# Moving the last group's layer-norm statistics across a block boundary, and reordering the routing-weight store on the sync queue

A Trainium2 kernel in raw Bass, reviewed for correctness before it was run.

## The reference

~~~python
import numpy as np
import jax
import jax.numpy as jnp
def _softmax(x, axis=-1):
    return jax.nn.softmax(x, axis=axis)
def _gelu(x):
    return jax.nn.gelu(x, approximate=True)
def _silu(x):
    return jax.nn.silu(x)
def _sigmoid(x):
    return jax.nn.sigmoid(x)
def _layernorm(x, axis=-1, eps=1e-05):
    m = jnp.mean(x, axis=axis, keepdims=True)
    v = jnp.var(x, axis=axis, keepdims=True)
    return (x - m) / jnp.sqrt(v + eps)
def _scatter_add(tgt, idx, src, axis=0):
    return tgt.at[idx].add(src)
def _segment_sum(src, seg, n):
    return jax.ops.segment_sum(src, seg, n)
kernel_name = 'mk_metaformer_d2_conv_nhwc512_r4_d45907'
def setup_inputs(seed: int=0):
    np.random.seed(seed)
    _w = jnp.asarray
    def _rec_inputs():
        import jax
        import jax.numpy as jnp
        _gk = jax.random.key(seed)
        x = -9.26e-05 + 0.9999 * jax.random.normal(jax.random.fold_in(_gk, 1), (8, 24, 24, 128), jnp.float32)
        return x
    x = _rec_inputs()
    def _L0_conv_setup():
        import jax, jax.numpy as jnp
        import numpy as np
        DIM = 128
        HID = 16
        MAX_LEN = 24
        key = jax.random.key(seed)
        ks = jax.random.split(key, 10)
        B, S = (8, 24)
        x = jax.random.normal(ks[0], (B, S, S, DIM), dtype=jnp.float32)
        s_in = 1.0 / np.sqrt(DIM)
        s_hid = 1.0 / np.sqrt(HID)
        return {'x': x, 'wq_w': jax.random.normal(ks[1], (HID, DIM), jnp.float32) * s_in, 'wq_b': jax.random.normal(ks[2], (HID,), jnp.float32) * 0.01, 'wk_w': jax.random.normal(ks[3], (HID, DIM), jnp.float32) * s_in, 'wk_b': jax.random.normal(ks[4], (HID,), jnp.float32) * 0.01, 'wv_w': jax.random.normal(ks[5], (HID, DIM), jnp.float32) * s_in, 'wv_b': jax.random.normal(ks[6], (HID,), jnp.float32) * 0.01, 'out_w': jax.random.normal(ks[7], (DIM, HID), jnp.float32) * s_hid, 'out_b': jax.random.normal(ks[8], (DIM,), jnp.float32) * 0.01, 'w_bias_table': jax.random.normal(ks[9], (MAX_LEN, MAX_LEN), jnp.float32) * 0.1}
    _L0_conv_all = _L0_conv_setup()
    _L0_conv_in = {k: v for k, v in _L0_conv_all.items() if k in ('wq_w', 'wq_b', 'wk_w', 'wk_b', 'wv_w', 'wv_b', 'out_w', 'out_b', 'w_bias_table')}
    del _L0_conv_all
    def _L0_ffn_setup():
        import jax, jax.numpy as jnp
        import numpy as np
        B, T, D = (4, 256, 128)
        E, TOP_K, H = (8, 2, 64)
        key = jax.random.key(seed)
        ks = jax.random.split(key, 8)
        s = 0.02
        return {'x': jax.random.normal(ks[0], (B, T, D), dtype=jnp.float32), 'router': jax.random.normal(ks[1], (D, E), dtype=jnp.float32) * s, 'shared_gate': jax.random.normal(ks[2], (D, H), dtype=jnp.float32) * s, 'shared_up': jax.random.normal(ks[3], (D, H), dtype=jnp.float32) * s, 'shared_down': jax.random.normal(ks[4], (H, D), dtype=jnp.float32) * s, 'W_gate': jax.random.normal(ks[5], (E, D, H), dtype=jnp.float32) * s, 'W_up': jax.random.normal(ks[6], (E, D, H), dtype=jnp.float32) * s, 'W_down': jax.random.normal(ks[7], (E, H, D), dtype=jnp.float32) * s}
    _L0_ffn_all = _L0_ffn_setup()
    _L0_ffn_in = {k: v for k, v in _L0_ffn_all.items() if k in ('router', 'shared_gate', 'shared_up', 'shared_down', 'W_gate', 'W_up', 'W_down')}
    del _L0_ffn_all
    def _L1_conv_setup():
        import jax, jax.numpy as jnp
        import numpy as np
        key = jax.random.key(seed)
        k1, k2, k3, k4, k5 = jax.random.split(key, 5)
        B, H, W, C = (4, 16, 16, 128)
        ratio = 8
        d = C // ratio
        x = jax.random.normal(k1, (B, H, W, C), dtype=jnp.float32)
        Wq = jax.random.normal(k2, (C, d), dtype=jnp.float32) * np.sqrt(2.0 / C)
        Wk = jax.random.normal(k3, (C, d), dtype=jnp.float32) * np.sqrt(2.0 / C)
        Wv = jax.random.normal(k4, (C, C), dtype=jnp.float32) * np.sqrt(2.0 / C)
        gamma = jax.random.normal(k5, (1,), dtype=jnp.float32)
        return {'x': x, 'Wq': Wq, 'Wk': Wk, 'Wv': Wv, 'gamma': gamma}
    _L1_conv_all = _L1_conv_setup()
    _L1_conv_in = {k: v for k, v in _L1_conv_all.items() if k in ('Wq', 'Wk', 'Wv', 'gamma')}
    del _L1_conv_all
    def _L1_ffn_setup():
        import jax, jax.numpy as jnp
        import numpy as np
        CAPACITY_FACTOR = 1.2
        key = jax.random.key(seed)
        k1, k2, k3 = jax.random.split(key, 3)
        B, S, D, E = (8, 1024, 128, 16)
        x = jax.random.normal(k1, (B, S, D), dtype=jnp.float32)
        switch_w = jax.random.normal(k2, (E, D), dtype=jnp.float32) * 0.02
        switch_b = jnp.zeros((E,), dtype=jnp.float32)
        expert_w = jax.random.normal(k3, (E, D, D), dtype=jnp.float32) * 0.02
        expert_b = jnp.zeros((E, D), dtype=jnp.float32)
        return {'x': x, 'switch_w': switch_w, 'switch_b': switch_b, 'expert_w': expert_w, 'expert_b': expert_b}
    _L1_ffn_all = _L1_ffn_setup()
    _L1_ffn_in = {k: v for k, v in _L1_ffn_all.items() if k in ('switch_w', 'switch_b', 'expert_w', 'expert_b')}
    del _L1_ffn_all
    return {'x': x, 'L0_conv_wq_w': _L0_conv_in['wq_w'], 'L0_conv_wq_b': _L0_conv_in['wq_b'], 'L0_conv_wk_w': _L0_conv_in['wk_w'], 'L0_conv_wk_b': _L0_conv_in['wk_b'], 'L0_conv_wv_w': _L0_conv_in['wv_w'], 'L0_conv_wv_b': _L0_conv_in['wv_b'], 'L0_conv_out_w': _L0_conv_in['out_w'], 'L0_conv_out_b': _L0_conv_in['out_b'], 'L0_conv_w_bias_table': _L0_conv_in['w_bias_table'], 'L0_ffn_router': _L0_ffn_in['router'], 'L0_ffn_shared_gate': _L0_ffn_in['shared_gate'], 'L0_ffn_shared_up': _L0_ffn_in['shared_up'], 'L0_ffn_shared_down': _L0_ffn_in['shared_down'], 'L0_ffn_W_gate': _L0_ffn_in['W_gate'], 'L0_ffn_W_up': _L0_ffn_in['W_up'], 'L0_ffn_W_down': _L0_ffn_in['W_down'], 'L1_conv_Wq': _L1_conv_in['Wq'], 'L1_conv_Wk': _L1_conv_in['Wk'], 'L1_conv_Wv': _L1_conv_in['Wv'], 'L1_conv_gamma': _L1_conv_in['gamma'], 'L1_ffn_switch_w': _L1_ffn_in['switch_w'], 'L1_ffn_switch_b': _L1_ffn_in['switch_b'], 'L1_ffn_expert_w': _L1_ffn_in['expert_w'], 'L1_ffn_expert_b': _L1_ffn_in['expert_b']}
def reference(x, L0_conv_wq_w, L0_conv_wq_b, L0_conv_wk_w, L0_conv_wk_b, L0_conv_wv_w, L0_conv_wv_b, L0_conv_out_w, L0_conv_out_b, L0_conv_w_bias_table, L0_ffn_router, L0_ffn_shared_gate, L0_ffn_shared_up, L0_ffn_shared_down, L0_ffn_W_gate, L0_ffn_W_up, L0_ffn_W_down, L1_conv_Wq, L1_conv_Wk, L1_conv_Wv, L1_conv_gamma, L1_ffn_switch_w, L1_ffn_switch_b, L1_ffn_expert_w, L1_ffn_expert_b):
    import jax
    import jax.numpy as jnp
    def _L0_conv_ref(x, wq_w, wq_b, wk_w, wk_b, wv_w, wv_b, out_w, out_b, w_bias_table):
        import jax, jax.numpy as jnp
        import numpy as np
        DIM = 128
        HID = 16
        MAX_LEN = 24
        B, H, W, C = x.shape
        q = jnp.einsum('bhwc,dc->bhwd', x, wq_w) + wq_b
        k = jnp.einsum('bhwc,dc->bhwd', x, wk_w) + wk_b
        v = jnp.einsum('bhwc,dc->bhwd', x, wv_w) + wv_b
        w_bias = w_bias_table[:H, :W]
        max_k = jnp.max(k, axis=0, keepdims=True)
        exp_k = jnp.exp(k - max_k)
        exp_w_bias = jnp.exp(w_bias)
        num = jnp.einsum('iw,bhwd->bhid', exp_w_bias, exp_k * v)
        den = jnp.einsum('iw,bhwd->bhid', exp_w_bias, exp_k)
        y = jax.nn.sigmoid(q) * num / den
        return jnp.einsum('bhwd,cd->bhwc', y, out_w) + out_b
    def _L0_ffn_ref(x, router, shared_gate, shared_up, shared_down, W_gate, W_up, W_down):
        import jax, jax.numpy as jnp
        import numpy as np
        B, T, D = (4, 256, 128)
        E, TOP_K, H = (8, 2, 64)
        b, t, d = x.shape
        n = b * t
        x_flat = x.reshape(n, d)
        shared_out = jax.nn.silu(x_flat @ shared_gate) * (x_flat @ shared_up) @ shared_down
        probs = jax.nn.softmax(x_flat @ router, axis=-1)
        topk_scores, topk_idx = jax.lax.top_k(probs, TOP_K)
        combine = jnp.zeros((n, E), dtype=x.dtype)
        combine = combine.at[jnp.arange(n)[:, None], topk_idx].set(topk_scores)
        gate = jax.nn.silu(jnp.einsum('nd,edh->enh', x_flat, W_gate))
        up = jnp.einsum('nd,edh->enh', x_flat, W_up)
        y = jnp.einsum('enh,ehd->end', gate * up, W_down)
        routed_out = jnp.einsum('ne,end->nd', combine, y)
        return (shared_out + routed_out).reshape(b, t, d)
    def _L1_conv_ref(x, Wq, Wk, Wv, gamma):
        import jax, jax.numpy as jnp
        import numpy as np
        B, H, W, C = x.shape
        N = H * W
        q = jnp.einsum('bhwc,cd->bhwd', x, Wq).reshape(B, N, -1)
        k = jnp.einsum('bhwc,cd->bhwd', x, Wk).reshape(B, N, -1)
        v = jnp.einsum('bhwc,cd->bhwd', x, Wv).reshape(B, N, C)
        energy = jnp.einsum('bid,bjd->bij', k, q)
        attn = jax.nn.softmax(energy, axis=-1)
        out = jnp.einsum('bij,bjc->bic', attn, v)
        out = out.reshape(B, H, W, C)
        return gamma * out
    def _L1_ffn_ref(x, switch_w, switch_b, expert_w, expert_b):
        import jax, jax.numpy as jnp
        import numpy as np
        CAPACITY_FACTOR = 1.2
        B, S, D = x.shape
        E = switch_w.shape[0]
        N = B * S
        xf = x.reshape(N, D)
        logits = xf @ switch_w.T + switch_b
        probs = jax.nn.softmax(logits, axis=-1)
        route_probs = jnp.max(probs, axis=-1)
        routes = jnp.argmax(probs, axis=-1)
        oh = jax.nn.one_hot(routes, E, dtype=jnp.int32)
        pos = jnp.take_along_axis(jnp.cumsum(oh, axis=0), routes[:, None], axis=1)[:, 0] - 1
        capacity = int(CAPACITY_FACTOR * N / E)
        keep = pos < capacity
        buf = jnp.zeros((E, capacity, D), dtype=xf.dtype).at[routes, pos].set(xf)
        y = jnp.einsum('ecd,efd->ecf', buf, expert_w) + expert_b[:, None, :]
        gathered = y[routes, jnp.minimum(pos, capacity - 1)]
        out = jnp.where(keep[:, None], gathered, xf) * route_probs[:, None]
        return out.reshape(B, S, D)
    def _gn(v, G=32, eps=1e-05):
        B_, H_, W_, C_ = v.shape
        g = v.reshape(B_, H_, W_, G, C_ // G)
        m = jnp.mean(g, axis=(1, 2, 4), keepdims=True)
        s = jnp.var(g, axis=(1, 2, 4), keepdims=True)
        return ((g - m) / jnp.sqrt(s + eps)).reshape(v.shape)
    def _ln_c(v, eps=1e-06):
        m = jnp.mean(v, axis=-1, keepdims=True)
        s = jnp.var(v, axis=-1, keepdims=True)
        return (v - m) / jnp.sqrt(s + eps)
    def _ln_t(v, eps=1e-05):
        m = jnp.mean(v, axis=-1, keepdims=True)
        s = jnp.var(v, axis=-1, keepdims=True)
        return (v - m) / jnp.sqrt(s + eps)
    def _to_tokens(v):
        B_, H_, W_, C_ = v.shape
        return v.reshape(B_, H_ * W_, C_)
    def _from_tokens(t, like):
        return t.reshape(like.shape)
    x = x + _L0_conv_ref(_ln_c(x), L0_conv_wq_w, L0_conv_wq_b, L0_conv_wk_w, L0_conv_wk_b, L0_conv_wv_w, L0_conv_wv_b, L0_conv_out_w, L0_conv_out_b, L0_conv_w_bias_table)
    t = _to_tokens(x)
    t = t + _L0_ffn_ref(_ln_t(t), L0_ffn_router, L0_ffn_shared_gate, L0_ffn_shared_up, L0_ffn_shared_down, L0_ffn_W_gate, L0_ffn_W_up, L0_ffn_W_down)
    x = _from_tokens(t, x)
    x = x + _L1_conv_ref(_ln_c(x), L1_conv_Wq, L1_conv_Wk, L1_conv_Wv, L1_conv_gamma)
    t = _to_tokens(x)
    t = t + _L1_ffn_ref(_ln_t(t), L1_ffn_switch_w, L1_ffn_switch_b, L1_ffn_expert_w, L1_ffn_expert_b)
    x = _from_tokens(t, x)
    return x
_drawn_inputs = setup_inputs
def setup_inputs(seed=0):
    import zlib
    import numpy as np
    out = dict(_drawn_inputs(seed))
    spreads = {'L1_ffn_switch_b': (0.0, 0.27), 'L1_ffn_expert_b': (0.0, 2.0)}
    factors = {'L0_conv_wq_b': 8.0,
     'L0_conv_wk_b': 64.0,
     'L0_conv_wv_b': 4.797,
     'L0_ffn_router': 8.0,
     'L0_ffn_shared_gate': 4.161,
     'L0_ffn_shared_up': 4.079,
     'L0_ffn_shared_down': 4.108,
     'L0_ffn_W_gate': 8.0,
     'L0_ffn_W_up': 8.0,
     'L0_ffn_W_down': 8.0,
     'L1_ffn_expert_w': 4.413}
    for name, (base, spread) in spreads.items():
        noise = np.random.default_rng([zlib.crc32(name.encode()), seed]).standard_normal(out[name].shape)
        drawn = base * np.exp(spread * noise) if base else spread * noise
        out[name] = jnp.asarray(drawn.astype(out[name].dtype))
    for name, factor in factors.items():
        out[name] = (out[name] * factor).astype(out[name].dtype)
    return out
~~~

## The kernel before

This version passed the check below.

Parts that the change does not touch are left out, as marked.

~~~python
from contextlib import ExitStack
import concourse.bass as bass
from concourse import mybir
F32 = mybir.dt.float32
F32R = mybir.dt.float32r
BF16 = mybir.dt.bfloat16
I32 = mybir.dt.int32
ALU = mybir.AluOpType
ACT = mybir.ActivationFunctionType
AX = mybir.AxisListType
B, S, C = 8, 24, 128
SS = S * S
N = B * SS
P = 128
NT = N // P
HID = 16
G96 = 4 * S
T96 = SS // G96
E2, H2 = 8, 64
NB2 = E2 // 2 + 1
E1 = 16
CAP = int(1.2 * N / E1)
SR = P
SLOTS = E1 * 3 * SR
GT = 9
CH = 3 * P
HALF = SS // 2
NB_SS = -(-SS // P)
EPS_C, EPS_T = 1e-6, 1e-5
K_ID, K_TRI, K_ONE, K_DIAG, K_SEL, K_SGN, K_PRI, K_EB = 0, 128, 256, 384, 480, 992, 994, 1026
K_N = K_EB + 16
K_COLS = K_N + NT
class Steps:
    def __init__(self, eng, sem):
        self.eng, self.sem, self.base, self.n = eng, sem, 0, 0
# ... lines 36 to 46 left out
def metaformer_kernel(nc, A, out):
    ctx = ExitStack()
    with ctx:
        def sb(name, shape, dt=F32):
            return ctx.enter_context(nc.sbuf_tensor(name, shape, dt))
        early, early_sems = ExitStack(), []
        def sem(name):
            early_sems.append(early.enter_context(nc.semaphore(name)))
# ... lines 55 to 57 left out
        def late_sem(name):
            return ctx.enter_context(nc.semaphore(name))
        def late_sems(name, n=2):
            return [late_sem(f"{name}{j}") for j in range(n)]
        R = sb("R", [P, NT, C])
# ... lines 63 to 65 left out
        NG = NT // GT
        st_all = sb("st", [P, NG, GT, 6])
        sm_all = sb("sm", [P, NG, 6, GT])
        rstd_all = sb("rstd", [P, NG, GT])
        st, sm, rstd = ([a[:, g] for g in range(NG)] for a in (st_all, sm_all, rstd_all))
        xTf = [sb(f"xTf{p}", [P, CH]) for p in range(2)]
        wide0 = sb("wide0", [P, 2 * NB_SS * NB_SS * P])
# ... lines 73 to 75 left out
        psum = [ctx.enter_context(nc.psum_tensor(f"ps{j}", [P, 1024], F32)) for j in range(4)]
        bank = [psum[j // 2][:, (j % 2) * 512:(j % 2) * 512 + 512] for j in range(8)]
        slots = nc.dram_tensor("slots", [2 * SLOTS + N, C], F32, kind="Internal").ap()
        combine_w = nc.dram_tensor("combine_w", [E2, N], F32, kind="Internal").ap()
        def norm_stats(d, src, n, p, rows, eps, var_ok, mean=0.5):
            for t in range(n):
                ins = nc.vector.bn_stats(st[p][:rows, t, :], src[:, t, :])
            norm_moments(d, ins, n, p, rows, eps, var_ok, mean)
        def norm_moments(d, ins, n, p, rows, eps, var_ok, mean=0.5):
            moments(d, ins, st[p][:rows, 0:n, :], sm[p], n, rows, eps, var_ok, mean)
        def moments(d, ins, s, m, n, rows, eps, var_ok, mean):
            d.did(ins)
# ... lines 88 to 100 left out
        NORM_STEPS = 7
        def norm_rstd(n, p, rows, rstd_ok):
            nc.gpsimd.tensor_tensor(rstd[p][:rows, :n], sm[p][:rows, 5, :n], neg_half[:rows, :n],
                                    ALU.pow).then_inc(rstd_ok, 1)
# ... lines 105 to 125 left out
        W_QK, W_V = wcol, wcol + C
# ... lines 127 to 130 left out
        def lsb(name, shape, dt=F32):
            return local.enter_context(nc.sbuf_tensor(name, shape, dt))
# ... lines 133 to 135 left out
        xall = stage1.enter_context(nc.sbuf_tensor("xall", [G96, B * T96, C], F32))
        NB1 = B * T96
        st1 = stage1.enter_context(nc.sbuf_tensor("st1", [G96, NB1, 6], F32))
        sm1 = stage1.enter_context(nc.sbuf_tensor("sm1", [G96, 4, NB1], F32))
        rstd1 = stage1.enter_context(nc.sbuf_tensor("rstd1", [G96, NB1], F32))
        half1 = stage1.enter_context(nc.sbuf_tensor("half1", [G96, 2 * T96], F32))
        scaled = [stage1.enter_context(nc.sbuf_tensor(f"scaled{j}", [G96, T96 * 3 * HID], F32)) for j in range(2)]
        centre = stage1.enter_context(nc.sbuf_tensor("centre", [P, P], F32))
        wc = stage1.enter_context(nc.sbuf_tensor("wc", [C, 3 * HID], F32))
        xaT = [wide0[:, p * SS:(p + 1) * SS] for p in range(2)]
        KB = (4, 5, 6)
# ... lines 147 to 154 left out
        with nc.Block() as block:
# ... lines 156 to 174 left out
            @block.gpsimd
            def _(pool):
                nc.gpsimd.memset(wo[:], 0.0).then_inc(wo0, 1)
                nc.gpsimd.memset(neg_half[:], -0.5).then_inc(msk, 1)
                nc.gpsimd.memset(half1[:], -0.5).then_inc(msk, 1)
                nc.gpsimd.memset(wide0[0:33, 2 * SS:N], 1.0).then_inc(msk, 1)
                pool.wait_ge(msk, 3)
                def add_bias(b):
                    pool.wait_ge(scl_ok, b + 1)
                    nc.gpsimd.tensor_tensor(kvq[:, b], scaled[b % 2][:].rearrange("p (t d) -> p t d", t=T96),
                                            bkvq[:].rearrange("p (t d) -> p t d", t=T96), ALU.add).then_inc(kvq_ok, 1)
                for i in range(B // 2):
                    at = slice(2 * T96 * i, 2 * T96 * (i + 1))
                    pool.wait_ge(var_ok, i + 1)
                    nc.gpsimd.tensor_tensor(rstd1[:, at], sm1[:, 3, at], half1[:], ALU.pow).then_inc(rstd_ok, 1)
                    if i == 0:
                        pool.wait_ge(ldb, 16)
                    else:
                        add_bias(2 * i - 2)
# ... lines 194 to 197 left out
            def _(dve):
                d = Steps(dve, dve1)
                def variances(i):
                    for b in (2 * i, 2 * i + 1):
                        dve.wait_ge(xa_in[b], 16)
                        for t in range(T96 * b, T96 * (b + 1)):
                            ins = nc.vector.bn_stats(st1[:, t, :], xall[:, t, :])
                    d.did(ins)
                    d.wait()
# ... lines 207 to 286 left out
        TD = T96 * HID
# ... lines 288 to 297 left out
        TOK = (6, 7, 0, 1)
# ... lines 299 to 303 left out
        def half(a, h):
            return a[:, 4 * h:4 * h + 4].rearrange("p b (t d) -> p b t d", t=T96)
        var3, rs3, dve3, nm3 = (sem(n) for n in "var3 rs3 dve3 nm3".split())
        xn3 = sems("xn3")
        nmr3 = [lsb(f"nmr3_{g}", [P, GT]) for g in range(2)]
        with nc.Block() as block:
            @block.vector
            def _(dve):
                d = Steps(dve, dve2)
                f = Steps(dve, dve3)
                def stats3(n):
                    dve.wait_ge(tok_ok, n + 1)
                    for t in range(3 * n, 3 * n + 3):
                        ins = nc.vector.bn_stats(st[t // GT][:, t % GT, :], R[:, t, :])
                    if n % 3 == 2:
                        norm_moments(f, ins, GT, n // 3, P, EPS_T, var3, mean=-0.5 if n < 6 else 0.5)
                d.did(nc.vector.tensor_reduce(kx[:], kv4[:, :, :, 0, :].rearrange("p b t d -> p t d b"), AX.X, ALU.max))
                d.wait()
# ... lines 322 to 330 left out
                                        konst[:G96, K_DIAG:K_DIAG + G96].rearrange("p (k i) -> p k i", k=4),
                                        tabT[:].unsqueeze(1).to_broadcast([G96, 4, S]), ALU.mult).then_inc(wmix, 1)
                for h in range(2):
                    dve.wait_ge(eks, h + 1)
                    nc.vector.tensor_tensor(half(ekv, h), half(ek, h), kv4[:, 4 * h:4 * h + 4, :, 1, :],
                                            ALU.mult).then_inc(ekvs, 1)
                for h in range(2):
                    m = mt[:, 2 * h:2 * h + 2]
                    dve.wait_ge(qTs, h + 1)
                    d.did(nc.vector.tensor_tensor(m[:, 1], bank[3 * h][:TD, :CH], m[:, 0], ALU.mult))
                    d.wait()
                    d.did(nc.vector.reciprocal(m[:, 0], m[:, 1]))
                    d.wait()
                    nc.vector.tensor_tensor(y[h][:], bank[3 * h + 1][:TD, :CH], m[:, 0], ALU.mult).then_inc(y_ok, 1)
                dve.wait_ge(split_h, 1)
                dve.wait_ge(ldr, 16)
                nc.vector.tensor_tensor(gu_w[1][:], wstage[:], gu_w[0][:].bitcast(F32), ALU.subtract)
                for i in range(2):
                    for j in range(NT // 6):
                        n = NT // 6 * i + j
                        dve.wait_ge(tok_ps, n + 1)
                        nc.vector.tensor_tensor(R[:, 3 * n:3 * n + 3, :], R[:, 3 * n:3 * n + 3, :],
                                                bank[TOK[n % len(TOK)]][:, :CH].rearrange("p (t c) -> p t c", c=C),
                                                ALU.add).then_inc(tok_ok, 1)
                        if n:
                            stats3(n - 1)
                stats3(NT // 3 - 1)
            @block.scalar
            def _(act):
                act.wait_ge(ldt, 64)
                nc.scalar.activation(tabT[:], tabT[:], ACT.Exp).then_inc(tab, 1)
                nc.scalar.activation(btd(eq), kv4[:, :, :, 2, :], ACT.Exp, scale=-1.0).then_inc(eqs, 1)
                for h in range(2):
                    act.wait_ge(ksub, h + 1)
                    nc.scalar.activation(ek[:, 4 * h:4 * h + 4], ek[:, 4 * h:4 * h + 4], ACT.Exp).then_inc(eks, 1)
                for h in range(2):
                    act.wait_ge(mix_ps, h + 1)
                    nc.scalar.activation(mt[:, 2 * h], bank[3 * h + 2][:TD, :CH], ACT.Copy).then_inc(qTs, 1)
                act.wait_ge(ones2, 1)
                for h in range(2):
                    act.wait_ge(y_ok, h + 1)
                    for t in range(1, T96, 2):
                        to = ytok[0:HID, :].rearrange("d (b t n) -> d b t n", b=B, t=T96)
                        act.dma_start(to[:, 4 * h:4 * h + 4, t, :],
                                      y[h][t * HID:(t + 1) * HID, :].rearrange("d (b n) -> d b n", b=4)
                                      ).then_inc(y_in[h], 16)
                    if h == 0:
                        act.wait_ge(lds, 16)
                        nc.scalar.activation(gu_w[0][:], wstage[:], ACT.Copy).then_inc(split_h, 1)
                for g in range(2):
                    act.wait_ge(nm3, g + 1)
                    for t in range(GT):
                        ins = nc.scalar.activation(xn[g][:, t, :], R[:, GT * g + t, :], ACT.Identity,
                                                   bias=nmr3[g][:, t:t + 1], scale=rstd[g][:, t:t + 1])
                        if t % 3 == 2:
                            ins.then_inc(xn3[g], 1)
            @block.gpsimd
            def _(pool):
                nc.gpsimd.memset(ytok[:, :2 * SS], 1.0).then_inc(ones2, 1)
                for g in range(NG):
                    pool.wait_ge(var3, g + 1)
                    norm_rstd(GT, g, P, rs3)
                    if g < 2:
                        pool.wait_ge(rs3, g + 1)
                        nc.gpsimd.tensor_tensor(nmr3[g][:], sm[g][:, 4, :], rstd[g][:], ALU.mult).then_inc(nm3, 1)
            @block.sync
            def _(sp):
                sp.dma_start(wd[:, 0:NB2 - 1, :], A["wd"].rearrange("(k p) c -> p k c", p=P)).then_inc(ld2, 16)
                sp.dma_start(wd[0:H2, NB2 - 1, :], A["wd_s"]).then_inc(ld2, 16)
                sp.dma_start(rt2[:], A["rt2"]).then_inc(ld2, 16)
                sp.wait_ge(ones2, 1)
                for h in range(2):
                    sp.wait_ge(y_ok, h + 1)
                    for t in range(0, T96, 2):
                        to = ytok[0:HID, :].rearrange("d (b t n) -> d b t n", b=B, t=T96)
                        sp.dma_start(to[:, 4 * h:4 * h + 4, t, :],
                                     y[h][t * HID:(t + 1) * HID, :].rearrange("d (b n) -> d b n", b=4)
                                     ).then_inc(y_in[h], 16)
                sp.dma_start(rt1[:], A["rt1"]).then_inc(ld2, 16)
                sp.dma_start(rb1[:], A["rb1"].rearrange("(o e) -> o e", o=1).to_broadcast([P, E1])).then_inc(ld2, 16)
                sp.dma_start(gam[:], A["gam"].rearrange("(o e) -> o e", o=1).to_broadcast([P, 1])).then_inc(ld2, 16)
                sp.dma_start(ew[:], A["ew"]).then_inc(ld2, 16)
                sp.dma_start(eb[:], A["eb"].rearrange("(o e) c -> o e c", o=1).to_broadcast([P, E1, C])).then_inc(ld2, 16)
                sp.dma_start(ebr[:], A["eb"]).then_inc(ld2, 16)
                sp.wait_ge(ld2, 16 * LOADS2)
            @block.tensor
            def _(pe):
# ... lines 418 to 428 left out
                for h in range(2):
                    pe.wait_ge(y_in[h], 16 * T96)
                    for j in range(NT // 6):
                        n = NT // 6 * h + j
                        if n >= len(TOK):
                            pe.wait_ge(tok_ok, n - len(TOK) + 1)
# ... lines 435 to 439 left out
        local.close()
        TRIPS3 = NG // 2
        BEFORE = 2
        var5, rs5, xn5, dve5, k0 = (late_sem(n) for n in "var5 rs5 xn5 dve5 k0".split())
        V = [sb(f"V{p}", [P, NB_SS, C + 1]) for p in range(2)]
        Q = [sb(f"Q{p}", [97, NB_SS * P], F32R) for p in range(3)]
        K = [sb(f"K{p}", [97, NB_SS * P], F32R) for p in range(3)]
        carry = sb("carry", [P, 2, E1])
        lg2 = sb("lg2", [P, NT, E2])
        mx = [sb(f"mx{p}", [P, NB_SS - 1 + P]) for p in range(2)]
        pt_tiles = [wide0[:, p * NB_SS * NB_SS * P:(p + 1) * NB_SS * NB_SS * P].rearrange("j (k i) -> j k i", k=NB_SS)
# ... lines 451 to 454 left out
        NXE = 9
# ... lines 456 to 465 left out
        wz3 = late_sem("wz3")
        cs, cin, cin0 = late_sems("cs", 3), late_sems("cin"), late_sem("cin_first")
        cT = lsb("cT", [E2, N])
        CB = [0, 1, 4, 5, 6, 7]
        TB = 4
        TH = NT // 2
        EARLY = TH // TB
        d8, ex8 = ([a[:, h * TH:(h + 1) * TH] for h in range(2)] for a in (
            lsb("d8", [P, NT, E2]), lsb("ex8", [P, NT, E2])))
        weights = lsb("weights", [P, NT, E2])
        w8 = [lsb(f"w8_{k}", [P, TH, E2]) for k in range(3)]
        col = [lsb(f"col{k}", [P, TH]) for k in range(2)]
# ... lines 478 to 499 left out
            d.wait()
            first_max(d, lg, w8[1], w8[2], col[1])
            d.did(nc.vector.tensor_tensor(w8[0][:], w8[0][:], w8[1][:], ALU.add))
        def weigh(d, h):
            d.eng.wait_ge(ex3, h + 1)
            d.did(nc.vector.tensor_reduce(col[0][:], ex8[h], AX.X, ALU.add))
            d.wait()
            d.did(nc.vector.reciprocal(col[1][:], col[0][:]))
            d.did(nc.vector.tensor_tensor(w8[1][:], w8[0][:], ex8[h], ALU.mult))
            d.wait()
            nc.vector.tensor_tensor(weights[:, h * TH:(h + 1) * TH], w8[1][:], wide(col[1]),
                                    ALU.mult).then_inc(spl3, 1)
        cB = [pt_tiles[0][:, 0:E2 // 2, 0:CH], pt_tiles[1][:, 0:E2 // 2, P:P + CH]]
        def spread(sp, c, first=0, done=None):
            at = slice(CH * c, CH * (c + 1))
            by_half = combine_w[:, at].rearrange("(k two) n -> two k n", two=2)
            end = E2 // 2 if done is None else first + 1
            for half in range(2):
                sp.dma_start(cB[c % 2][H2 * half:H2 * (half + 1), first:end],
                             by_half[half:half + 1, first:end].to_broadcast([H2, end - first, CH])
                             ).then_inc(cin[c % 2] if done is None else done, 16)
        WB = (0, 4, 5, 6) + (4,) * (NT // TB - EARLY)
        def store_weights(sp, first, end, done):
            at = slice(first * TB * P, end * TB * P)
            sp.wait_ge(cH3, end)
            sp.dma_start(combine_w[:, at], cT[:, at]).then_inc(done, 16)
        def router_gpsimd():
            nc.gpsimd.memset(wd[H2:P, NB2 - 1, :], 0.0).then_inc(wz3, 1)
        def router_vector(dve):
            def apply(g):
                dve.wait_ge(rs3, g + 1)
                dve.wait_ge(tr3, 3 * (g - 1))
                for t in range(GT):
                    ins = nc.vector.tensor_scalar(xn[g % 2][:, t, :], R[:, GT * g + t, :], sm[g][:, 4, t:t + 1],
                                                  rstd[g][:, t:t + 1], ALU.subtract, ALU.mult)
                    if t % 3 == 2:
                        ins.then_inc(xn3[g % 2], 1)
            def low_halves3(g):
                for u in range(3 * g, 3 * g + 3):
                    dve.wait_ge(xt3, u + 1)
                    at = slice(CH * u, CH * (u + 1))
                    nc.vector.tensor_tensor(xTL[:, at], bank[CB[u % 6]][:, :CH], xTH[:, at].bitcast(F32),
                                            ALU.subtract).then_inc(xl3, 1)
            def keep_logits(g):
                u = 3 * g + 2
                dve.wait_ge(lm3[u % 2], u // 2 + 1)
                nc.vector.tensor_copy(lg2[:, GT * g:GT * (g + 1), :],
                                      bank[2 + g % 2][:, :GT * E2].rearrange("p (t e) -> p t e", e=E2)
                                      ).then_inc(lg3[g % 2], 1)
            low_halves3(0)
            apply(2)
            low_halves3(1)
            keep_logits(0)
            apply(3)
            keep_logits(1)
            dve.wait_ge(lg3[1], 1)
            d = Steps(dve, dve3b)
            choose(d, 0)
            weigh(d, 0)
            for g in range(2, NG):
                low_halves3(g)
                keep_logits(g)
            dve.wait_ge(lg3[1], 2)
            choose(d, 1)
            return d
        def weights_copy(act, b):
            act.wait_ge(cps3, b + 1)
            nc.scalar.activation(cT[:, b * TB * P:(b + 1) * TB * P], bank[WB[b]][:E2, :], ACT.Copy).then_inc(cH3, 1)
        def router_scalar(act):
            for i in range(TRIPS3):
                for u in range(6):
                    q, n = u % 2, 3 * i + u // 2
                    if (i, u) == (1, 2):
                        act.wait_ge(sl3, 1)
                        nc.scalar.activation(ex8[0], d8[0], ACT.Exp).then_inc(ex3, 1)
                    act.wait_ge(tr3, 6 * i + u + 1)
# ... lines 576 to 580 left out
                    if (i, u) == (1, 4):
                        weights_copy(act, 0)
            for b in range(1, EARLY):
                weights_copy(act, b)
            act.wait_ge(sl3, 2)
            nc.scalar.activation(ex8[1], d8[1], ACT.Exp).then_inc(ex3, 1)
            nc.scalar.activation(once[0:1, 0:1], konst[0:1, K_ID:K_ID + 1], ACT.Silu)
        def weights_transposed(b):
            for t in range(TB):
                last = nc.tensor.transpose(bank[WB[b]][:E2, t * P:(t + 1) * P], weights[:, b * TB + t, :], ident)
            last.then_inc(cps3, 1)
        def router_tensor(pe):
# ... lines 593 to 618 left out
            pe.wait_ge(xl3, CHUNKS - 1)
            for b in range(1, EARLY):
                weights_transposed(b)
            pe.wait_ge(xl3, CHUNKS)
# ... lines 623 to 636 left out
        GN = GT * P
        ZFILLS = SLOTS // (SR * 12) + NT // 12
        CHUNKS = N // CH
        UNITS = CHUNKS * NB2
        LAG = 3
# ... lines 642 to 649 left out
        STATS_AT, RSTD_AT, NORM_AT = (20, 37), (25, 42), (28, 46)
        FIRST_T, FIRST_QK = (32, 34, 36), (38, 40, 42, 44)
        FIRST_E = ((46, 4), (47, 7), (48, 4), (50, 4), (52, 4), (52, 7), (54, 4), (56, 4), (57, 7), (58, 4))
        JB = [(k * P, min(P, SS - k * P)) for k in range(NB_SS)]
# ... lines 654 to 657 left out
        FILLS, QK_FILLS = 27, 15
        LATE_W = (4, 6, 8, 10, 12)
        def rows_to(sp, n):
            q = n % 3
            sp.dma_start(Q[q][0:64, :SS].bitcast(F32), sQK[n % 2][0:64, :].bitcast(F32)).then_inc(qk_in[n % 2], 16)
            sp.dma_start(K[q][0:64, :SS].bitcast(F32), sQK[n % 2][64:128, :].bitcast(F32)).then_inc(qk_in[n % 2], 16)
        def moe_gpsimd(pool):
                z = Steps(pool, k0)
                firsts = [(K[q][:], 0.0) for q in range(3)] + [(Q[q][64:97, :], 0.0) for q in range(3)]
                firsts += [(Q[q][r:r + 1, :], -1.0) for q in range(3) for r in (64, 96)]
# ... lines 668 to 673 left out
                for u in range(UNITS):
# ... lines 675 to 677 left out
                    if u == 0:
                        pool.wait_ge(cin0, 32)
                    else:
                        pool.wait_ge(cin[c % 2], 32 * (c // 2 + 1))
                    pool.wait_ge(s_ok, u + 1)
                    if v >= 2:
                        pool.wait_ge(h_ok, pair_unit(v - 2) + 1)
                    nc.gpsimd.tensor_tensor(t4[v % 2], cB[c % 2][:, u % NB2, :], s4[u % 2], ALU.mult).then_inc(t_ok, 1)
                    if v == 8:
                        nc.gpsimd.memset(zrow, 0.0).then_inc(z4, 1)
                    elif u in RSTD_AT:
                        g = RSTD_AT.index(u)
                        pool.wait_ge(var5, g + 1)
                        norm_rstd(GT, g, P, rs5)
                    elif v > 8 and z.n < len(firsts) and u - 1 not in RSTD_AT:
                        ap, value = firsts[z.n]
                        pool.wait_ge(t_ok, v + 1)
                        z.did(nc.gpsimd.memset(ap.bitcast(F32), value))
                        z.wait()
                assert z.n == len(firsts) == FILLS
                z.wait()
        def moe_sync(sp):
                store_weights(sp, 0, 1, cs[0])
                sp.wait_ge(cs[0], 16)
                spread(sp, 0, 0, cin0)
                spread(sp, 0, 1)
                store_weights(sp, 1, EARLY, cs[1])
                sp.wait_ge(cs[1], 16)
                spread(sp, 1)
                sp.wait_ge(t_ok, NB2 - 1)
                spread(sp, 2)
                store_weights(sp, EARLY, NT // TB, cs[2])
                sp.wait_ge(t_ok, 2 * (NB2 - 1))
                spread(sp, 3)
                sp.wait_ge(cs[2], 16)
                sp.wait_ge(z4, 1)
                for c in range(4, CHUNKS):
                    sp.wait_ge(t_ok, (NB2 - 1) * (c - 1))
                    spread(sp, c)
                    if c in (CHUNKS - 3, CHUNKS - 2):
                        n = c - CHUNKS + 3
                        sp.wait_ge(k0, QK_FILLS)
                        sp.wait_ge(sth, 2 * (n + 1))
                        rows_to(sp, n)
                    for k in range(4 * (c - 4), min(4 * (c - 3), SLOTS // (SR * 12))):
                        sp.dma_start(slots[k * SR * 12:(k + 1) * SR * 12, :].rearrange("(p t) c -> p t c", t=12),
                                     zrow[:SR]).then_inc(zf4, 16)
                    if c - 8 in range(NT // 12):
                        first = SLOTS + (c - 8) * P * 12
                        sp.dma_start(slots[first:first + P * 12, :].rearrange("(p t) c -> p t c", t=12),
                                     zrow).then_inc(zf4, 16)
                sp.wait_ge(zf4, 16 * ZFILLS)
                for done in early_sems:
                    sp.sem_clear(done)
        def moe_tensor(pe):
                def product3(o, w, at):
                    nc.tensor.matmul(o, gu_w[0][:, w], xTH[:, at], start=True, stop=False)
                    nc.tensor.matmul(o, gu_w[0][:, w], xTL[:, at], start=False, stop=False)
                    return nc.tensor.matmul(o, gu_w[1][:, w], xTH[:, at], start=False, stop=True)
                def feed(u):
                    c, k = divmod(u, NB2)
# ... lines 739 to 800 left out
                for u in range(UNITS + LAG):
# ... lines 802 to 808 left out
                    if u in LATE_W:
                        b = EARLY + LATE_W.index(u)
                        pe.wait_ge(spl3, 2)
                        pe.wait_ge(cH3, b)
# ... lines 813 to 822 left out
        def moe_scalar(act):
# ... lines 824 to 838 left out
                for u in range(UNITS + LAG + 1):
                    if u + 1 < UNITS:
                        silu(u + 1)
                    if u in LATE_W:
                        weights_copy(act, EARLY + LATE_W.index(u))
                    if u + 1 == UNITS:
                        nc.scalar.activation(once[0:1, 1:2], konst[0:1, K_ID:K_ID + 1], ACT.Exp)
# ... lines 846 to 861 left out
        def moe_vector(dve, d3):
# ... lines 863 to 878 left out
                def stats(g, part):
                    if part == 0:
                        dve.wait_ge(R_ok, 3 * (g + 1))
                    for t in range(3 * part, 3 * part + 3):
                        ins = nc.vector.bn_stats(st[g][:, t, :], R[:, GT * g + t, :])
                    if part == 2:
                        norm_moments(f, ins, GT, g, P, EPS_C, var5)
                def normalised(g, part):
                    if part == 0:
# ... lines 888 to 907 left out
                def first_maxima():
# ... lines 909 to 912 left out
                    nc.vector.tensor_reduce(mx[0][:m, NB_SS - 1:NB_SS], half_mx[:m, NB_SS - 1, :], AX.X,
                                            ALU.max).then_inc(mx0, 1)
                f = Steps(dve, dve5)
                for u in range(UNITS + 1):
                    if u < UNITS:
# ... lines 918 to 941 left out
        PT = pt_tiles
        PT_AT = [0, P - SS % P]
        SPLIT = 5
        gidx = sb("gidx", [P, NT], I32)
        prob = sb("prob", [P, NT])
        local = ExitStack()
        ctx.callback(local.close)
# ... lines 949 to 967 left out
        NBANK = 4
        TR_AT, YE_AT = (2, 3), (4, 5)
        ROUTED = NG - 1
        DENSE0 = GT * ROUTED
        GROUP = ((0, 9), (9, 18), (18, 31), (31, 36))
        FIRST2 = GROUP[2][0]
        TAIL = ((18, 21), (21, 24), (24, 27), (27, 31), (31, 34), (34, 36))
        TAIL_AT = (2, 3, 2, 3, 2, 3)
        SETS = ((27, 28), (29, 30), (31, 32), (33, 34, 35))
        STEPS = [(k, q) for k in range(len(SETS)) for q in range(4)]
# ... lines 978 to 989 left out
        NYE = 6
# ... lines 991 to 1024 left out
        def ahead(n):
            g, chunks = ((n + 3) // 2, (0, 1)) if n % 2 else ((n + 2) // 2, (2,))
            return (g, chunks) if 0 <= g < NG else (None, ())
        def behind(n, lag):
            g = (n - lag) // 2
            return g if (n - lag) % 2 == 0 and 0 <= g < NG else None
        def xn_buffer(g):
            return xn[g % 2] if g < NG - 1 else wide0[:, :GT * C].rearrange("p (t c) -> p t c", c=C)
        def l_bank(g, c):
            return bank[2] if (g, c) == (1, 2) else bank[4 + c % 2]
        def router_in(g, c):
            return xTf[(3 * g + c) % 2]
        def group_size(g):
            return GROUP[g][1] - GROUP[g][0]
        def route(what, g):
            a = routing[what][g]
            return a[:, :, :group_size(g)] if what == "cm" else a[:, :group_size(g), :]
        def tail_xn(t):
            return xn[0][:, t - FIRST2, :] if t < DENSE0 else wide0[:, (t - DENSE0) * C:(t - DENSE0 + 1) * C]
        def tail_xT(c):
            first, end = TAIL[c]
            return xTf[c % 2][:] if first < DENSE0 else xTd[:, (first - DENSE0) * P:(end - DENSE0) * P]
        def per_expert(c, n=GT):
            return c.unsqueeze(2).to_broadcast([P, n, E1])
        with nc.Block() as block:
            @block.gpsimd
            def _(pool):
                router_gpsimd()
                moe_gpsimd(pool)
                for g in range(BEFORE, NG):
                    p = g % 2
                    pool.wait_ge(var5, g + 1)
                    pool.wait_ge(xn5, g - 1)
                    norm_rstd(GT, p, P, rs5)
                    pool.wait_ge(rs5, g + 1)
                    pool.wait_ge(t_ps, 3 * (g - 1))
                    for t in range(GT):
                        ins = nc.gpsimd.tensor_scalar(xn[p][:, t, :], R[:, GT * g + t, :], sm[p][:, 4, t:t + 1],
                                                      rstd[p][:, t:t + 1], ALU.subtract, ALU.mult)
                    ins.then_inc(xn5, 1)
                def scatter(g, ts):
                    if ts[0] == 0:
                        pool.wait_ge(sx6, g + 1)
                    for t in ts:
                        nc.gpsimd.indirect_dma_start(
                            slots, bass.IndirectOffsetOnAxis(sidx[g % 2][:, t:t + 1], 0),
                            xn_buffer(g)[:, t, :], None).then_inc(sc6[g % 2], 16)
                def rstd6(g):
                    p = g % 2
                    pool.wait_ge(var6, g + 1)
                    norm_rstd(GT, p, P, rs6)
                    pool.wait_ge(rs6, 2 * g + 1)
                    nc.gpsimd.tensor_tensor(nmr[p][:], sm[p][:, 4, :], rstd[p][:], ALU.mult).then_inc(rs6, 1)
                def rstd_tail(g):
                    n, at = group_size(g), slice(GROUP[g][0] - FIRST2, GROUP[g][1] - FIRST2)
                    pool.wait_ge(var6, g + 1)
                    nc.gpsimd.tensor_tensor(rstdT[:, at], smT[g - 2][:, 5, :], neg_half[:, :n], ALU.pow).then_inc(rs6, 1)
                    pool.wait_ge(rs6, 2 * g + 1)
                    nc.gpsimd.tensor_tensor(nmrT[:, at], smT[g - 2][:, 4, :], rstdT[:, at], ALU.mult).then_inc(rs6, 1)
                pool.wait_ge(zf4, 16 * ZFILLS)
                rstd6(0)
                rstd6(1)
# ... lines 1087 to 1091 left out
                scatter(2, range(GT))
                pool.wait_ge(pv, NB_SS * B)
                for j in range(NYE):
                    pool.wait_ge(st7[j], 16 * len(range(j, E1, NYE)))
                for t in range(GT * ROUTED):
                    nc.gpsimd.indirect_dma_start(
# ... lines 1098 to 1100 left out
            def _(sp):
# ... lines 1102 to 1126 left out
                for part in range(1, 5):
                    put_part(part)
                put_dense(31, NT, 2)
                for part in range(5, ROUTED * 3):
                    put_part(part)
                sp.wait_ge(o8, 16 * (ROUTED * 3 + 2))
            @block.vector
            def _(dve):
                d = Steps(dve, dve5)
                o_step = Steps(dve, rr5)
                r = Steps(dve, r6)
                def maximum(n, k):
                    m = JB[k][1]
# ... lines 1140 to 1237 left out
                def place_index(g):
# ... lines 1239 to 1243 left out
                    r.wait()
                    trash = konst[:, K_N:K_N + NT][:, at]
                    r.did(nc.vector.tensor_tensor(c[:, 6, :n], c[:, 6, :n], trash, ALU.subtract))
                    r.wait()
# ... lines 1248 to 1256 left out
                def weigh_dense(g):
# ... lines 1258 to 1269 left out
                    nc.vector.tensor_tensor(drop_w[:, at], prob[:, first:GROUP[g][1]], c[:, 7, k:],
                                            ALU.subtract).then_inc(dw9, 1)
                d.base = BEFORE * NORM_STEPS
                residual = moe_vector(dve, router_vector(dve))
                low_row(0)
                low_halves(-1)
                for n in range(B):
                    stats = n + 2 if n in (0, 1) else behind(n, 3)
                    for k in range(NB_SS):
# ... lines 1279 to 1284 left out
                        if stats is not None and k < 3:
# ... lines 1286 to 1291 left out
                            for t in range(3 * k, 3 * k + 3):
                                to = st[stats % 2][:, t, :] if stats < 2 or n < 2 else stT[:, t, :]
                                ins = nc.vector.bn_stats(to, R[:, GT * stats + t, :])
                        if k == 2 and behind(n, 5) is not None:
                            add_bias(behind(n, 5), 0)
# ... lines 1297 to 1313 left out
                    if stats is not None and n < B - 1:
                        norm_moments(d, ins, GT, stats % 2, P, EPS_C if n in (0, 1) else EPS_T,
                                     var5 if n in (0, 1) else var6, mean=0.5 if n in (0, 1) else -0.5)
                    if 0 <= n + 1 < B:
# ... lines 1318 to 1323 left out
                def stats_tail(first, end):
                    for t in range(first, end):
                        ins = nc.vector.bn_stats(stT[:, t - FIRST2, :], R[:, t, :])
                    return ins
                def moments_tail(g, ins):
                    first, end = GROUP[g]
                    moments(d, ins, stT[:, first - FIRST2:end - FIRST2, :], smT[g - 2], end - first, P, EPS_T, var6, -0.5)
                dve.wait_ge(o_ok, NB_SS * (B - 1))
                moments_tail(2, stats_tail(DENSE0, GROUP[2][1]))
# ... lines 1333 to 1421 left out
                add_expert_bias(31, 35, 4, 2, last=False)
                add_expert_bias(35, NT, 5, 2)
                for part in range(5, ROUTED * 3):
                    combine(part)
# ... lines 1426 to 1546 left out
            def _(pe):
# ... lines 1548 to 1797 left out
                weights_across(31, 35, 4, done=False)
                weights_across(35, NT, 5)
                dense(12)
                pe.wait_ge(wc9, 2)
                expert_bias(31, 35, 4, done=False)
                expert_bias(35, NT, 5)
                for j in range(13, 16):
                    dense(j)
        local.close()
def constants():
# ... lines 1808 to 1822 left out
    k[:, K_EB:K_EB + E1] = np.arange(E1) * 3 * SR
    k[:, K_N:K_N + NT] = SLOTS + np.arange(NT)[None, :] * P + row[:, None]
    return k
def lay_out(inputs):
# ... lines 1827 to 1830 left out
    qk = [np.tile(g["L1_conv_Wq"], (1, 4)), np.tile(g["L1_conv_Wk"], (1, 4))]
    return {
# ... lines 1833 to 1835 left out
        "bkvq": np.tile(np.concatenate([g[f"L0_conv_w{n}_b"] for n in "kvq"]), T96)[None],
# ... lines 1837 to 1849 left out
def kernel(**inputs):
# ... lines 1851 to 1855 left out
    A = {n[3:]: nc.dram_tensor(n, a.shape, mybir.dt.from_np(a.dtype), kind="ExternalInput").ap()
         for n, a in arrays.items()}
    out = nc.dram_tensor("out", (B, S, S, C), F32, kind="ExternalOutput").ap()
# ... lines 1859 to 1862 left out
~~~

## The change

The vector engine finished the token stage with the statistics of the last three tiles and the moments of group 3, which held up the barrier although the router needs that group last. The change moves this work, and the matching power operation on GpSimd, to the start of the next block, where it overlaps the router's first transposes and matmuls. On the sync queue, the store of the late half of the routing weights now follows the spread of chunk 3. That spread therefore no longer waits for weights it does not read.

~~~diff
--- before.py
+++ after.py
@@ -353,9 +353,8 @@
                                                 bank[TOK[n % len(TOK)]][:, :CH].rearrange("p (t c) -> p t c", c=C),
                                                 ALU.add).then_inc(tok_ok, 1)
                         if n:
                             stats3(n - 1)
-                stats3(NT // 3 - 1)
             @block.scalar
             def _(act):
                 act.wait_ge(ldt, 64)
                 nc.scalar.activation(tabT[:], tabT[:], ACT.Exp).then_inc(tab, 1)
@@ -386,9 +385,9 @@
                             ins.then_inc(xn3[g], 1)
             @block.gpsimd
             def _(pool):
                 nc.gpsimd.memset(ytok[:, :2 * SS], 1.0).then_inc(ones2, 1)
-                for g in range(NG):
+                for g in range(NG - 1):
                     pool.wait_ge(var3, g + 1)
                     norm_rstd(GT, g, P, rs3)
                     if g < 2:
                         pool.wait_ge(rs3, g + 1)
@@ -522,10 +521,12 @@
         def store_weights(sp, first, end, done):
             at = slice(first * TB * P, end * TB * P)
             sp.wait_ge(cH3, end)
             sp.dma_start(combine_w[:, at], cT[:, at]).then_inc(done, 16)
-        def router_gpsimd():
+        def router_gpsimd(pool):
             nc.gpsimd.memset(wd[H2:P, NB2 - 1, :], 0.0).then_inc(wz3, 1)
+            pool.wait_ge(var3, NG)
+            norm_rstd(GT, NG - 1, P, rs3)
         def router_vector(dve):
             def apply(g):
                 dve.wait_ge(rs3, g + 1)
                 dve.wait_ge(tr3, 3 * (g - 1))
@@ -545,8 +546,13 @@
                 dve.wait_ge(lm3[u % 2], u // 2 + 1)
                 nc.vector.tensor_copy(lg2[:, GT * g:GT * (g + 1), :],
                                       bank[2 + g % 2][:, :GT * E2].rearrange("p (t e) -> p t e", e=E2)
                                       ).then_inc(lg3[g % 2], 1)
+            f = Steps(dve, dve3)
+            f.n = (NG - 1) * NORM_STEPS
+            for t in range(GT - 3, GT):
+                ins = nc.vector.bn_stats(st[NG - 1][:, t, :], R[:, GT * (NG - 1) + t, :])
+            norm_moments(f, ins, GT, NG - 1, P, EPS_T, var3)
             low_halves3(0)
             apply(2)
             low_halves3(1)
             keep_logits(0)
@@ -705,11 +711,11 @@
                 sp.wait_ge(cs[1], 16)
                 spread(sp, 1)
                 sp.wait_ge(t_ok, NB2 - 1)
                 spread(sp, 2)
-                store_weights(sp, EARLY, NT // TB, cs[2])
                 sp.wait_ge(t_ok, 2 * (NB2 - 1))
                 spread(sp, 3)
+                store_weights(sp, EARLY, NT // TB, cs[2])
                 sp.wait_ge(cs[2], 16)
                 sp.wait_ge(z4, 1)
                 for c in range(4, CHUNKS):
                     sp.wait_ge(t_ok, (NB2 - 1) * (c - 1))
@@ -1048,9 +1054,9 @@
             return c.unsqueeze(2).to_broadcast([P, n, E1])
         with nc.Block() as block:
             @block.gpsimd
             def _(pool):
-                router_gpsimd()
+                router_gpsimd(pool)
                 moe_gpsimd(pool)
                 for g in range(BEFORE, NG):
                     p = g % 2
                     pool.wait_ge(var5, g + 1)
~~~

## The check

The check is the build for the chip, then a run in the instruction-level simulator with its race detector on. The run must end, and the outputs must be finite and agree with the reference within bounds. The ways it can end:

A. it passes
B. a data race: two accesses to the same memory (SBUF, PSUM or DRAM) that nothing orders, a PSUM bank conflict among them
C. a semaphore race: a wait that different increments can meet, or an increment or clear that is not ordered with a wait and can change what the wait sees
D. deadlock or hang: instructions wait on each other for ever, whether the build finds the cycle, the simulator stops, or the run times out
E. NaN or inf turns up in an output or on the way
F. wrong values: finite, but they differ from the reference by more than the check allows
G. a read of memory that was never written or still holds another tile's data, or an access out of bounds
H. the build refuses the kernel: no space, an operand or instruction that the hardware rules do not allow, or a check of the builder such as low-precision accumulation
I. the chip stops the program with an error

## The review, before the run

The numbers are NT = 36, GT = 9, NG = 4, NORM_STEPS = 7, NB2 = 5, EARLY = 4, CH = 384.

**Tiles covered.** In the token block `if n: stats3(n - 1)` now runs stats3 for 0 to 10, which is tiles 0 to 32 and the moments of groups 0, 1 and 2. The new loop `for t in range(GT - 3, GT)` writes `st[3][:, 6..8]` from `R[:, 33..35]`. The old call used mean 0.5 for n = 11, and that is the default now used. No tile is lost or doubled.

**R and st across the boundary.** This place deserves the least trust. The deleted `dve.wait_ge(tok_ok, 12)` ordered the last add into R before its `bn_stats`. Now only the end of the Block does, and it also covers the unsignalled `bn_stats` of tiles 27 to 32. The Trainium skill's Vector engine page says a same-engine read after write needs more than program order, so the barrier must include completion. The existing code already appears to rely on that. `kx` and `btd(eq)` read `kv4` at the start of the token block with no wait on `kvq_ok`, although GpSimd wrote it in an earlier block. Closed, short of seeing the barrier code.

**dve3 counts.** Three groups at seven steps leave `dve3` at 21, and `f.n = (NG - 1) * NORM_STEPS` is 21. The first wait is for 22. The factor 7 is confirmed by `d.base = BEFORE * NORM_STEPS`, which already continues `dve5` after two `norm_moments` calls.

**var3 and rs3.** The GpSimd loop over `range(NG - 1)` waits for var3 at 1, 2 and 3, all reached in the token block. `pool.wait_ge(var3, NG)` needs the fourth, which DVE issues before any cross-engine wait of its own in the new block. GpSimd then raises rs3 to 4. `apply(2)` waits for 3 and `apply(3)` for 4. There is no cycle.

**sm[3] and rstd[3].** `apply(3)` reads `sm[3][:, 4]` and `rstd[3]` after rs3 reaches 4. That follows var3, which other users already trust for row 4 (`nmr3`). Later stages use indices 0 and 1, so nothing overwrites them.

**Clearing early semaphores.** SP runs `sp.sem_clear(done)` over all early semaphores, and dve3 and var3 are now used in the same block as the clear. SP first waits for z4, raised by GpSimd at v == 8, after its var3 wait. SP also waits for cH3, which follows DVE's router through the weights, the transposes and the ACT copies. DVE's dve3 waits come before that in program order. The clear is ordered, as it already was for rs3 and xn3.

**Store order on SP.** `store_weights(sp, 4, 9)` writes columns 2048 to 4607 of combine_w. Spread 3 reads 1152 to 1535, covered by cs[1] (512 to 2047). Spread 5 is the first to reach past 2048, and `sp.wait_ge(cs[2], 16)` still precedes chunk 4.

**cB reuse.** Spread 3 overwrites `cB[1]` after `t_ok >= 8`, so v = 4 to 7, which is chunk 1, has been read. `cin[1]` goes from 32 to 64 only after chunk 1's wait for 32 was met.

**Deadlock on SP.** `t_ok >= 8` depends on chunks 0 and 1 only. cH3 = 9 comes from ACT at u = 12, before chunk 3 is needed. Spread 3 is released earlier than before, so this side only loosens.

**Rest.** PSUM banks, shapes and dtypes are untouched. The definition and the call of `router_gpsimd(pool)` agree. The arithmetic is unchanged.

Chances: A 87%, B 5%, C 3%, D 2%, E 0.5%, F 1%, G 0.5%, H 0.5%, I 0.5%.

Forecast: A

## The result

The version failed with a data race.

~~~text
RaceCondition: Serialization hazard (Pool instruction with Q7 core 0 writing SBUF partitions 64-79 then Pool instruction with Q7 core 4 writing SBUF partitions 64-79): the earlier instruction is Pool instruction #28 and engine Pool is only synchronized with Pool instructions through #27 when the current instruction issues; two Q7 cores both reading, or both writing, the same 16 SBUF partitions at the same time can corrupt data and hang the Pool engine (seen on trn2 hardware). Make the Pool engine wait for the earlier instruction's completion before it issues the current one.
Earlier instruction:
I-709 :  PL Memset out=[dt.float32@wd_set+41472:[[640, 64], [1, 128]]] mode=Const constant=0  update:S[wz3]++1
Current instruction:
I-711 :  PL TensorTensor wait:S[var3]>=4 out=[dt.float32@rstd_set+27:[[36, 128], [1, 9]]] in=[dt.float32@sm_set+207:[[216, 128], [1, 9]], dt.float32@neg_half_set:[[13, 128], [1, 9]]] op=AluOpType.pow  update:S[rs3]++1
~~~

## The repair

A later version passed the same check. Against the failing version:

~~~diff
--- before.py
+++ after.py
@@ -518,20 +518,22 @@
                              by_half[half:half + 1, first:end].to_broadcast([H2, end - first, CH])
                              ).then_inc(cin[c % 2] if done is None else done, 16)
         WB = (0, 4, 5, 6) + (4,) * (NT // TB - EARLY)
         def store_weights(sp, first, end, done):
             at = slice(first * TB * P, end * TB * P)
             sp.wait_ge(cH3, end)
             sp.dma_start(combine_w[:, at], cT[:, at]).then_inc(done, 16)
         def router_gpsimd(pool):
             nc.gpsimd.memset(wd[H2:P, NB2 - 1, :], 0.0).then_inc(wz3, 1)
+            pool.wait_ge(wz3, 1)
             pool.wait_ge(var3, NG)
             norm_rstd(GT, NG - 1, P, rs3)
+            pool.wait_ge(rs3, NG)
         def router_vector(dve):
             def apply(g):
                 dve.wait_ge(rs3, g + 1)
                 dve.wait_ge(tr3, 3 * (g - 1))
                 for t in range(GT):
                     ins = nc.vector.tensor_scalar(xn[g % 2][:, t, :], R[:, GT * g + t, :], sm[g][:, 4, t:t + 1],
                                                   rstd[g][:, t:t + 1], ALU.subtract, ALU.mult)
                     if t % 3 == 2:
                         ins.then_inc(xn3[g % 2], 1)
~~~

## Why

**The two instructions.** The change puts a new Pool instruction directly behind one that already stood in `router_gpsimd`. `nc.gpsimd.memset(wd[H2:P, NB2 - 1, :], 0.0).then_inc(wz3, 1)` writes partitions 64 to 127. Behind it now come `pool.wait_ge(var3, NG)` and `norm_rstd(GT, NG - 1, P, rs3)`, which writes `rstd[3]` on all 128 partitions.

The offsets in the message confirm the pair. 41472 = 64 * 640 + 4 * 128, which is partition 64, slice `NB2 - 1`. `rstd_set+27` is 3 * 9, group 3. `sm_set+207` is 3 * 54 + 5 * 9, row 5 of group 3.

**Why they clash.** The two share no bytes, so this is no ordinary overlap. The message places Q7 core 0 on partitions 64-79 for the memset and core 4 on the same partitions for the tensor_tensor. That fits 16-partition shares dealt out from the instruction's start partition: the memset starts at 64, the power operation at 0. The checker forbids two cores writing one group of 16 partitions at the same time.

**Why nothing orders them.** Program order on Pool does not suffice. The Trainium skill's GPSIMD page says that a core starts the next instruction when its own share is done, while other cores may still be writing. The only wait between the two is for var3 at 4. DVE raises that after `bn_stats` and `norm_moments` on group 3, and the printed code there has no wait on `wz3`. Pool was therefore synchronized through #27 and not with #28, the memset.

**Why the old version passed.** `norm_rstd` for group 3 stood in the previous Block, ahead of the memset. Its run shows that whatever Pool instruction followed the memset was ordered or did not clash. Part of `moe_gpsimd` is left out, so the exact chain is not settled.

**The repair.** `pool.wait_ge(wz3, 1)` removes the fault. The memset is the one printed increment of `wz3`, and Pool now waits for its completion before it issues the power operation. This is a cure: it is what the message asks for, and by the same page an instruction with writes completes only when all eight cores are done and the data has landed in SBUF.

`pool.wait_ge(rs3, NG)` comes after the failing instruction and cannot remove this message. It orders the power operation before the next Pool instruction. For the tensor_tensor into `t4` it may be redundant. DVE's `apply(3)` waits for rs3 at 4 before `weigh(d, 0)`. The weights then pass through the transposes, `weights_copy`, `store_weights` and `spread`, and so to `cin0`, for which Pool waits. Some waits of that chain, and lines of `moe_gpsimd` ahead of the loop, are left out. Whether the check passes without this second wait is not run.

The moved statistics, `f.n`, the loop over `range(NG - 1)` and the reordered `store_weights` all remain in the version that passed. They were not the fault.

## On a chip

Yes, it can do harm: the tool message says that such a pair "can corrupt data and hang the Pool engine (seen on trn2 hardware)", and the GPSIMD skill page agrees that consecutive Pool instructions are no barrier between the cores. Whether this pair would really overlap depends on timing, since the wait on var3 probably gives the short memset time to finish, but nothing in the code guarantees it.

## The review in hindsight

The review followed the new power operation only across engines: "DVE issues before any cross-engine wait of its own in the new block. GpSimd then raises rs3 to 4." It never asked what orders that operation against the Pool instruction just ahead of it. Pool was taken as in order with itself, although the review raised that very question for the Vector engine.

The printed code gave the signs. `router_gpsimd` holds a memset that starts at partition 64 and a full-height operation, with no wait on `wz3` between them. In `moe_gpsimd` the memsets of `Q[q][64:97, :]` are fenced by `pool.wait_ge(t_ok, v + 1)` before and `z.wait()` after. The condition `u - 1 not in RSTD_AT` also keeps a memset out of the trip after a `norm_rstd`.

The skill's GPSIMD page warns that consecutive Pool instructions are no barrier. Its fixed map of cores to partitions, however, would not by itself predict core 0 on partitions 64-79; that came from the message.

The tile coverage, the dve3, var3 and rs3 counts and the store order were sound. Those parts stayed in the version that passed.

## What to carry to other kernels

When an instruction moves to another place in the Pool queue, check it against its new neighbours on Pool as well as against other engines. Two Pool instructions with different start partitions can put different Q7 cores on the same 16 partitions, and where nothing orders the two the checker can object even when they write different tensors. Wait on the earlier instruction's own semaphore before issuing the later one; a wait on another engine orders the two only if that engine's increment is itself ordered after the earlier Pool instruction's completion.
